# A change to a kernel

A Trainium2 kernel in raw Bass. Each change is traced through the code before it is run; then its result is given, and at the end why.

## The inputs

From the reference program:

~~~python
kernel_name = 'mk_xattn_ffn_d1_seqx_r8_339f2f'
~~~

The reference program's inputs, by name, type and shape:

~~~text
x: float32 [16, 56, 256]
ctx_2048: float32 [16, 1500, 256]
L0_xattn_q_w: float32 [256, 2048]
L0_xattn_q_b: float32 [2048]
L0_xattn_k_w: float32 [256, 2048]
L0_xattn_k_b: float32 [2048]
L0_xattn_v_w: float32 [256, 2048]
L0_xattn_v_b: float32 [2048]
L0_xattn_ki_w: float32 [256, 2048]
L0_xattn_ki_b: float32 [2048]
L0_xattn_vi_w: float32 [256, 2048]
L0_xattn_vi_b: float32 [2048]
L0_xattn_o_w: float32 [2048, 256]
L0_xattn_o_b: float32 [256]
L0_xattn_nq_s: float32 [2048]
L0_xattn_nkt_s: float32 [2048]
L0_xattn_nki_s: float32 [2048]
L0_ffn_router_w: float32 [32, 256]
L0_ffn_expert_bias: float32 [32]
L0_ffn_gate_w: float32 [32, 128, 256]
L0_ffn_up_w: float32 [32, 128, 256]
L0_ffn_down_w: float32 [32, 256, 128]
L0_ffn_shared_gate_w: float32 [128, 256]
L0_ffn_shared_up_w: float32 [128, 256]
L0_ffn_shared_down_w: float32 [256, 128]
~~~

## The kernel

This version passes the check below. Parts that the changes do not touch are left out, as marked.

~~~python
import concourse.bass as bass
from concourse import mybir
from contextlib import ExitStack
F32 = mybir.dt.float32
F32R = mybir.dt.float32r
ACT = mybir.ActivationFunctionType
ALU = mybir.AluOpType
ds = bass.ds
P = 128
B, S, DIM = 16, 56, 256
NC = DIM // P
N = B * S
H, D = 16, 128
INNER = H * D
N_IMG, L = 257, 1500
HS = H * S
HALF = HS // 2
IMG_TILES = -(-N_IMG // P)
TXT_TILES = -(-(L - N_IMG) // P)
TILES = IMG_TILES + TXT_TILES
ROWS = [min(P, N_IMG - P * t) for t in range(IMG_TILES)] + \
       [min(P, L - N_IMG - P * t) for t in range(TXT_TILES)]
LONE = IMG_TILES - 1
assert ROWS[LONE] == 1
# ... lines 25 to 30 stand in the diff
NTOK = N // TOK
EPS_RMS, EPS_LN = 1e-6, 1e-5
E, K_TOP, I = 32, 4, 128
ALPHA = 7.0
SMALL = {"qb": 0, "nq": 16, "kb": 32, "nk": 64, "vb": 96, "ob": 128, "end": 130}
STAGE_RING, CTX_RING, TWICE_RING, U_RING = 3, 4, 2, 2
RANK_RING = 4
GRAM, SC, SC_RING = 4, 5, 3
P_RING = 3
# ... lines 40 to 47 stand in the diff
def rank_slot(t):
    s = int(t >= IMG_TILES)
    start, end = (0, IMG_TILES) if s == 0 else (IMG_TILES, TILES)
    mine = lambda k: 2 * s + (k - start) % 2
# ... lines 52 to 57 stand in the diff
    if t == TILES - 1:
# ... lines 59 to 62 left out
def layer_norm(nc, ctx, tag, xT, keep, banks, sem):
    make, sem = sem, lambda n: make(f"{tag}_{n}")
    sums, centred, squared, var, var_eps, rstd, rstd_wide, done = [
        sem(n) for n in ("sums", "centred", "squared", "var", "var_eps", "rstd", "rstd_wide", "done")]
# ... lines 67 to 70 left out
    def tensor(pe, ones, ident, meanwhile=(lambda: None, lambda: None)):
        for half in range(2):
# ... lines 73 to 87 left out
        for i in range(NTOK):
            half, at = divmod(TOK * i, N // 2)
# ... lines 90 to 114 left out
def build(nc, xT_in, ctx_in, lone_in, qw_in, kw_in, kwb_in, vw_in, small_in, router_in, bias_in, ffn_in, out):
    ctx = ExitStack()
    with ctx:
        def sb(name, shape, dt=F32, stack=ctx):
            return stack.enter_context(nc.sbuf_tensor(name, shape, dt))
        def sem(name, stack=ctx):
            return stack.enter_context(nc.semaphore(name))
        probs_dram = nc.dram_tensor("probs_by_expert", [E, N], F32, kind="Internal").ap()
        psum = ctx.enter_context(nc.psum_tensor("psum", [P, 8, 512], F32))
        xT = sb("xT", [P, NC, N])
        ident = sb("ident", [P, P])
        ones = sb("ones", [P, P])
        minus_half = sb("minus_half", [P, 16])
        attn = ExitStack()
        with attn:
            small = sb("small", [P, SMALL["end"]], stack=attn)
            key_scale = sb("key_scale", [P, 2, H], stack=attn)
# ... lines 132 to 136 left out
            ones_r = sb("ones_r", [P, P], F32R, attn)
            zeros = sb("zeros", [P, 1], stack=attn)
# ... lines 139 to 147 left out
            with proj:
                x_high = sb("x_high", [P, NC, N], F32R, proj)
                x_low = sb("x_low", [P, NC, N], F32R, proj)
                bias_high = sb("bias_high", [P, BIAS_FLAT], F32R, proj)
                bias_low = sb("bias_low", [P, BIAS_FLAT], F32R, proj)
                square_w = sb("square_w", [P, H, 1 + 2 * H], F32R, proj)
                begun = prologue(nc, xT_in, kwb_in, small_in, psum, xT, ident, ones, minus_half, zeros, small, key_scale,
# ... lines 155 to 161 stand in the diff
        experts(nc, router_in, bias_in, ffn_in, out, probs_dram, psum, xT, ident, ones, minus_half)
def prologue(nc, xT_in, kwb_in, small_in, psum, xT, ident, ones, minus_half, zeros, small, key_scale, bias_high,
             bias_low, v_bias, x_high, x_low, gram_high, gram_low, lin_rows, lin_pick, ones_r, square_w):
    ctx = ExitStack()
    with ctx:
        sb = lambda n, s, dt=F32: ctx.enter_context(nc.sbuf_tensor(n, s, dt))
        spent = []
        def sem(n):
            spent.append(nc.alloc_semaphore(name=n))
            return spent[-1]
# ... lines 172 to 179 left out
        GRAM = 3
# ... lines 181 to 329 left out
def project(nc, qw_in, kw_in, psum, ident, minus_half, zeros, small, key_scale, bias_high, bias_low, x_high, x_low,
            square_w, u_dram, beta_dram, u_stage, u_raw, q_rms_wide, is_safe, u_stored, banks_set, first_tiles):
    ctx = ExitStack()
    with ctx:
        sb = lambda n, s, dt=F32: ctx.enter_context(nc.sbuf_tensor(n, s, dt))
        sem = lambda n: ctx.enter_context(nc.semaphore(n))
        LOADS, QRING, WRING = 4, 3, 2
        SUMS, BETA, ROWS_SQ = 4, 6, 1 + 2 * H
# ... lines 338 to 340 left out
        q_high, q_low = sb("q_high", [P, QRING, N], F32R), sb("q_low", [P, QRING, N], F32R)
# ... lines 342 to 374 left out
        bank = {unit: n % 4 for unit, n in place.items()}
        def emptied(unit):
            kind = unit[0]
# ... lines 378 to 386 left out
        def done(unit):
# ... lines 388 to 428 left out
        def sync_stores(sp, s, heads=range(H - U_RING, H)):
# ... lines 430 to 432 left out
        def tensor(pe):
# ... lines 434 to 486 left out
            at = claim(("flip",))
# ... lines 488 to 495 left out
            for half in range(2):
                at = claim(("wide", half))
# ... lines 498 to 505 left out
            at = claim(("flat",))
            pe.wait_ge(bound_step, 4)
            nc.tensor.matmul(psum[0:1, at, 0:TOK], bound_max[:, :], ident[0:TOK, 0:TOK], start=True, stop=True)\
                .then_inc(bound_flat, 1)
            pe.wait_ge(wk_split, H)
# ... lines 511 to 517 stand in the diff
                act.wait_ge(wq_loaded[h % LOADS], 16 * (h // LOADS + 1))
# ... lines 519 to 531 left out
            def take(h):
                bias = small[:, SMALL["qb"] + h:SMALL["qb"] + h + 1]
                if h >= QRING:
                    act.wait_ge(u_done, 8 * (h - QRING + 1))
                for half in range(2):
                    unit = ("q", h, half)
                    if h >= 1:
                        act.wait_ge(square_split, 2 * (h - 1) + half + 1)
                    act.wait_ge(q_done, done(unit))
                    src = psum[:, bank[unit], 0:HALF]
                    nc.scalar.activation(q_high[:, h % QRING, cols(half)], src, ACT.Identity, bias=bias)
                    nc.scalar.activation(q_square[:, cols(half)], src, ACT.Square, bias=bias)\
                        .then_inc(q_taken, 1)
# ... lines 545 to 577 left out
        def vector(dve):
# ... lines 579 to 591 left out
            def take(h):
                bias = small[:, SMALL["qb"] + h:SMALL["qb"] + h + 1]
                for half in range(2):
                    dve.wait_ge(q_taken, 2 * h + half + 1)
                    V.scalar_tensor_tensor(q_low[:, h % QRING, cols(half)], psum[:, bank["q", h, half], 0:HALF], bias,
                                           q_high[:, h % QRING, cols(half)].bitcast(F32), ALU.add, ALU.subtract)\
                        .then_inc(q_split, 1)
# ... lines 599 to 630 left out
            sums = psum[0:TOK, bank["flip",], 0:NTOK * ROWS_SQ].rearrange("p (i k) -> p i k", i=NTOK)
# ... lines 632 to 654 left out
        def gpsimd(gp):
# ... lines 656 to 667 left out
                    first_tiles[5](gp)
# ... lines 669 to 675 stand in the diff
    with ctx:
        sb = lambda n, s, dt=F32: ctx.enter_context(nc.sbuf_tensor(n, s, dt))
        spent = []
        def sem(n):
            spent.append(nc.alloc_semaphore(name=n))
            return spent[-1]
# ... lines 682 to 688 left out
        junk = sb("junk", [P, DIM + 1], mybir.dt.bfloat16)
# ... lines 690 to 696 stand in the diff
        lone_loaded = sem("lone_loaded")
        beta_again, first_split = sem("beta_again"), sem("first_split")
        ctx_loaded = [sem(f"ctx_loaded{i}") for i in range(STAGE_RING + 1)]
        ctx_high, ctx_low, stage_used = sem("ctx_high"), sem("ctx_low"), sem("stage_used")
        gram_done, norm_summed, key_norm = sem("gram_done"), sem("norm_summed"), sem("key_norm")
        def first_loads(sp):
            sp.dma_start(lone_keys[:, :], lone_in).then_inc(lone_loaded, 16)
            for t in range(PREP + 1):
                sp.dma_start(stage[:, t, :], ctx_in[t, :, :]).then_inc(ctx_loaded[t], 16)
# ... lines 706 to 730 left out
        def first_low(gp):
            nat = slice(DIM, 2 * DIM)
            for t in range(PREP):
# ... lines 734 to 737 left out
                nc.gpsimd.tensor_tensor(c_twice[:, t, 0:DIM], stage[:, t, nat], c_low[:, t, nat].bitcast(F32),
                                        ALU.add).then_inc(stage_used, 1)
# ... lines 740 to 744 left out
        o_raw = sb("o_raw", [P, 4, HS])
        lone_probs = sb("lone_probs", [P, 2, HALF])
        lone_terms = sb("lone_terms", [P, 2, HALF])
# ... lines 748 to 755 stand in the diff
        O = 0
# ... lines 757 to 767 stand in the diff
        max_twice = flat[:, 2 * HS:2 * HS + DIM + 1]
        at = 2 * HS + DIM + 1
        max_ms, max_root, max_inverse = [flat[:, at + TILES * i:at + TILES * (i + 1)] for i in range(3)]
# ... lines 771 to 786 left out
        lone_step, lone_summed, lone_high_ready, lone_split = (
            sem("lone_step"), sem("lone_summed"), sem("lone_high_ready"), sem("lone_split"))
        u_scaled, u_high_ready, u_split = sem("u_scaled"), sem("u_high_ready"), sem("u_split")
# ... lines 790 to 799 stand in the diff
            back, k = before(t, CTX_RING)
            return AVERAGES * (it - back) + averaged(2 * k + 1) + CREDIT["av_done"]
# ... lines 802 to 809 left out
        def cols_of(half):
# ... lines 811 to 816 stand in the diff
        @block.sync
        def _(sp):
            def load_tile(it, t):
                back, k = before(t, STAGE_RING)
                sp.wait_ge(stage_used, TILES * (it - back) + k + 1 + CREDIT["stage_used"])
# ... lines 822 to 825 left out
            def load_u(it, s, signal):
                load_rms(it, s, signal)
                for r in (2 * s, 2 * s + 1):
                    sp.dma_start(u_raw[:, r, :].rearrange("p (h q) -> p h q", h=H),
                                 u_dram[:, :, r, ds(S * it, S)].rearrange("h p q -> p h q")).then_inc(signal, 16)
            def stored(s):
                for x in u_stored:
                    sp.wait_ge(x, 16 * (H // U_RING + s))
# ... lines 834 to 852 stand in the diff
                sp.dma_start(recip_wide[:, s, :], recip_dram[ds(2 * it + s, 1), :].rearrange("a n -> (a n)")
                             .partition_broadcast(P)).then_inc(recip_loaded, 16)
            def store_o(it, s):
                sp.wait_ge(o_scaled, 4 * it + 2 * s + 2 + CREDIT["o_scaled"])
# ... lines 857 to 869 left out
            def maxima(it):
# ... lines 871 to 876 left out
                    sp.wait_ge(max_tile_done, TILES * it + t + CREDIT["max_tile_done"])
# ... lines 878 to 880 left out
                sp.dma_start(negative_dram[ds(it, 1), :, :].rearrange("a k n -> n (a k)"), negative.bitcast(F32),
                             allow_slow_non_contiguous=True)\
                    .then_inc(max_listed, 16)
                sp.dma_start(inverse_dram[ds(TILES * it, TILES), :, :].rearrange("t r n -> n t r"),
                             inverse.bitcast(F32),
                             allow_slow_non_contiguous=True)\
                    .then_inc(max_listed, 16)
# ... lines 888 to 910 stand in the diff
                    if not safe:
                        load_negative(it, IMAGE)
                        load_rank(it, 0)
                    for t in range(TILES):
# ... lines 915 to 934 left out
                        if has_next and t == 6:
                            last = (2 * IMG_TILES - 1) % SC_RING
                            sp.wait_ge(seeded[last], PER_BANK[last] * it + 2 * IMG_TILES // SC_RING)
                            load_beta(it + 1, IMAGE)
                        if has_next and t == 7:
                            sp.wait_ge(u_split, 4 * it + 4)
                            if safe and not has_prev:
                                stored(TEXT)
                            load_u(it + 1, TEXT, u_loaded[TEXT])
# ... lines 944 to 958 stand in the diff
            project_sync(sp)
# ... lines 960 to 973 left out
            with sp.Else():
                for s in range(2):
                    sp.sem_inc(u_loaded[s], 48)
                batches(sp, body_of(True), tail)
        @block.tensor
# ... lines 979 to 985 stand in the diff
                nc.tensor.matmul(out, high, rlow, start=False, stop=False, **kw)
                return nc.tensor.matmul(out, low, rhigh, start=False, stop=stop, **kw)
            def gram_products(k, s):
                for c in range(NC):
                    for i, part in enumerate((gram_high, gram_low)):
                        nc.tensor.matmul(psum[:, GRAM, 0:WB], c_high[:, k, c * P:(c + 1) * P],
                                         part[:, s, c, :], start=c == 0 and i == 0, stop=False)
                return nc.tensor.matmul(psum[:, GRAM, 0:WB], lin_pick[:, :], lin_rows[:, s, :], start=False, stop=True)
            def gram(it, t):
# ... lines 995 to 1001 stand in the diff
                if t in (0, IMG_TILES):
                    pe.wait_ge(u_split, 4 * it + 2 * s + half + 1)
                if t == LONE:
                    pe.wait_ge(lone_split, 2 * it + half + 1 + CREDIT["lone_split"])
                elif half == 0:
                    pe.wait_ge(ctx_low, TILES * it + t + 1)
                pe.wait_ge(seeded[u % SC_RING], PER_BANK[u % SC_RING] * it + u // SC_RING + 1)
                out = psum[:, bank_of(u), 0:HALF]
                if t == LONE:
                    for part in (lone_high, lone_low):
                        last = nc.tensor.matmul(out, ones_r[:, :], part[:, half, :], start=False, stop=True,
                                                skip_group_check=True)
                else:
                    for c in range(NC):
                        w = slice(c * P, (c + 1) * P)
                        last = three(out, c_high[:, k, w], c_low[:, k, w], u_high[:, 2 * s + c, cols],
                                     u_low[:, 2 * s + c, cols], False, True, skip_group_check=True)
                if not safe:
                    i = rank_slot(t)[0]
                    if half == 0:
                        of_slot = [x for x in range(TILES) if rank_slot(x)[0] == i]
                        pe.wait_ge(rank_loaded[i], 16 * (len(of_slot) * it + of_slot.index(t) + 1))
                    if t in (0, IMG_TILES):
# ... lines 1025 to 1030 stand in the diff
                k, n = slot(t, CTX_RING), ROWS[t]
                if t == LONE:
                    return
                pe.wait_ge(probs_split, UNITS * it + u + 1 + CREDIT["probs_split"])
                first, last_tile = t in (0, IMG_TILES), t in (LONE - 1, TILES - 1)
                if t == 0:
                    pe.wait_ge(o_copied, 2 * it + half - 1 + CREDIT["o_copied"])
                for c in range(NC):
                    w = slice(DIM + c * P, DIM + (c + 1) * P)
# ... lines 1040 to 1074 stand in the diff
                        if has_prev:
# ... lines 1076 to 1084 stand in the diff
                    s = int(t >= IMG_TILES)
                    pe.wait_ge(max_low, TILES * it + t + 1)
                    pe.wait_ge(max_tile_done, TILES * it + t + CREDIT["max_tile_done"])
# ... lines 1088 to 1095 left out
                pe.wait_ge(max_tile_done, TILES * (it + 1) + CREDIT["max_tile_done"])
# ... lines 1097 to 1111 left out
        @block.scalar
# ... lines 1113 to 1119 stand in the diff
                k, st = slot(t, CTX_RING), slot(t, STAGE_RING)
# ... lines 1121 to 1124 left out
                copy(c_high[:, k, :], stage[:, st, :]).then_inc(ctx_high, 1)
            def split_u(it, s, half):
# ... lines 1127 to 1130 left out
                copy(u_high[:, 2 * s:2 * s + 2, cols], u_raw[:, 2 * s:2 * s + 2, cols]).then_inc(u_high_ready, 1)
            def exponentials(it, u):
                t, half = divmod(u, 2)
                act.wait_ge(scores_done, UNITS * it + u + 1 + CREDIT["scores_done"])
                if half == 0:
# ... lines 1136 to 1141 stand in the diff
                out = lone_probs[:, half, :] if t == LONE else src
                nc.scalar.activation(out, src, ACT.Exp, scale=key_rms[:, t:t + 1]).then_inc(exp_done, 1)
            def split_lone(it, half):
                act.wait_ge(lone_summed, 2 * it + half + 1)
                act.wait_ge(scores_done, UNITS * (it - 1) + 2 * LONE + half + 1 + CREDIT["scores_done"])
                copy(lone_high[:, half, :], lone_terms[:, half, :]).then_inc(lone_high_ready, 1)
            def copy_o(it, half):
# ... lines 1149 to 1167 stand in the diff
                        split_lone(it, step - 1)
                    if has_prev:
# ... lines 1170 to 1179 stand in the diff
                        split_u(it, TEXT, TEXT_SPLIT.index(step))
                    if has_next and step in IMAGE_SPLIT:
                        split_u(it + 1, IMAGE, IMAGE_SPLIT.index(step))
# ... lines 1183 to 1191 stand in the diff
                for t in range(TILES):
                    act.wait_ge(max_loaded, 16 * (TILES * it + t + 1))
                    act.wait_ge(max_scores, TILES * it + t + CREDIT["max_scores"])
                    copy(c_high[:, MAX_SLOT, :], stage[:, MAX_SLOT, :]).then_inc(max_high, 1)
                act.wait_ge(max_scores, TILES * (it + 1) + CREDIT["max_scores"])
# ... lines 1197 to 1201 left out
        @block.vector
# ... lines 1203 to 1209 stand in the diff
            def sub(out, a, b):
                return nc.vector.tensor_tensor(out, a, b, ALU.subtract)
            def probs_of(u):
                return lone_probs[:, u % 2, :] if u // 2 == LONE else psum[:, bank_of(u), 0:HALF]
# ... lines 1214 to 1219 stand in the diff
                    .then_inc(seeded[u % SC_RING], 1)
            def seed_after(it, u, has_next):
# ... lines 1222 to 1233 left out
            def split_probs(it, u):
# ... lines 1235 to 1241 left out
                dve.wait_ge(av_done, AVERAGES * it + averaged(u - 2) + CREDIT["av_done"])
                dve.wait_ge(o_stored[IMAGE], 32 * it + CREDIT["o_stored"])
                for c in range(NC):
                    last = nc.vector.scalar_tensor_tensor(
                        o_raw[:, c, cols_of(half)], lone_probs[:, half, :], lone_row[:, c:c + 1],
                        psum[:, O + 2 * half + c, 0:HALF], ALU.mult, ALU.add)
                last.then_inc(probs_split, 1)
# ... lines 1249 to 1271 stand in the diff
                dve.wait_ge(lone_split, n - 1 + CREDIT["lone_split"])
                nc.vector.tensor_scalar(terms, u_raw[:, 0, cols_of(half)], lone_keys[:, ds(NC * it, 1)], None, ALU.mult)\
                    .then_inc(lone_step, 1)
                dve.wait_ge(lone_step, n + 1)
# ... lines 1276 to 1322 stand in the diff
                dve.wait_ge(max_u_high, it + 1)
                sub(u_low[:, :, :], u_raw[:, :, :], u_high[:, :, :].bitcast(F32)).then_inc(max_u_split, 1)
# ... lines 1325 to 1340 left out
                    dve.wait_ge(max_tile_done, T + CREDIT["max_tile_done"])
# ... lines 1342 to 1387 left out
        def _(gp):
            gp.sem_inc(stage_used, CREDIT["stage_used"])
            gp.sem_inc(o_scaled, CREDIT["o_scaled"])
            gp.sem_inc(lone_split, CREDIT["lone_split"])
# ... lines 1392 to 1412 left out
            def scale_rows(s, heads, rms):
                at = u_raw[:, 2 * s:2 * s + 2, heads.start * S:heads.stop * S].rearrange("p r (h q) -> p r h q", q=S)
# ... lines 1415 to 1423 left out
            def first_rows(heads, n):
                at = slice(heads.start * S, heads.stop * S)
# ... lines 1426 to 1441 left out
            def scale_o(it, s, half):
# ... lines 1443 to 1449 left out
                at = o_raw[:, 2 * s:2 * s + 2, cols]
# ... lines 1451 to 1513 left out
def outputs(nc, vw_in, psum, xT, zeros, small, v_bias, o_dram, spent):
    ctx = ExitStack()
    with ctx:
        sb = lambda n, s, dt=F32: ctx.enter_context(nc.sbuf_tensor(n, s, dt))
        sem = lambda n: ctx.enter_context(nc.semaphore(n))
# ... lines 1519 to 1582 left out
        def _(act):
# ... lines 1584 to 1595 left out
            def take(n):
                h = n // 2
                act.wait_ge(v_done, n + 1)
                if n >= RING:
                    act.wait_ge(y_done, n - RING + 1)
                nc.scalar.activation(v_high[:, n % RING, :], psum[:, V_BANK + n % 4, 0:HALF], ACT.Identity,
                                     bias=v_bias[:, h:h + 1]).then_inc(v_high_ready, 1)
# ... lines 1603 to 1613 left out
        def _(dve):
# ... lines 1615 to 1624 left out
            def take(n):
                h = n // 2
                dve.wait_ge(v_high_ready, n + 1)
                V.scalar_tensor_tensor(v_low[:, n % RING, :], psum[:, V_BANK + n % 4, 0:HALF], v_bias[:, h:h + 1],
                                       v_high[:, n % RING, :].bitcast(F32), ALU.add, ALU.subtract).then_inc(v_split, 1)
# ... lines 1630 to 1639 left out
            for half in range(2):
                dve.wait_ge(y_done, 2 * (H - 1) + half + 1)
                for c in range(NC):
                    at = xT[:, c, half * HALF:(half + 1) * HALF]
# ... lines 1644 to 1657 left out
def experts(nc, router_in, bias_in, ffn_in, out, probs_dram, psum, xT, ident, ones, minus_half):
    ctx = ExitStack()
    with ctx:
        sb = lambda n, s, dt=F32: ctx.enter_context(nc.sbuf_tensor(n, s, dt))
        sem = lambda n: ctx.enter_context(nc.semaphore(n))
        RT = N // P
# ... lines 1664 to 1668 left out
        x_high, x_low = sb("ffn_x_high", [P, NC, N], F32R), sb("ffn_x_low", [P, NC, N], F32R)
        router = sb("router", [P, NC, E])
        e_bias = sb("e_bias", [P, E])
        logit, absolute, u, w, lnw, big, small, mask, score = [
# ... lines 1673 to 1676 left out
        p_sum, p_rec = sb("chosen_sum", [P, RT]), sb("chosen_rec", [P, RT])
# ... lines 1678 to 1985 left out
    by_head = lambda w: w.reshape(NC, P, H, D).transpose(2, 1, 0, 3).reshape(H, P, DIM)
    flipped = lambda w: w.reshape(DIM, H, D).transpose(1, 2, 0)
    row = lambda v: v.reshape(H, D).T
    small = np.concatenate([row(g["q_b"]), row(g["nq_s"]), row(g["ki_b"]), row(g["k_b"]), row(g["nki_s"]),
                            row(g["nkt_s"]), row(g["vi_b"]), row(g["v_b"]), g["o_b"].reshape(NC, P).T], axis=1)
    up_T = lambda w: w.reshape(-1, I, NC, P).transpose(0, 3, 2, 1).reshape(-1, P, DIM)
    ffn = np.zeros((E + 3, P, 3 * DIM), np.float32)
    for at, gate, up, down in ((slice(1, E + 1), f["gate_w"], f["up_w"], f["down_w"]),
                               (slice(0, 1), f["shared_gate_w"][None], f["shared_up_w"][None],
                                f["shared_down_w"][None])):
# ... lines 1996 to 2017 left out
~~~

## The check

Each version is built for the chip and then run in the instruction-level simulator with its race detector on. The run must end, and the outputs must be finite and agree with the reference within bounds. A version can fail by a data race, a semaphore race, a deadlock, NaN or inf, wrong values, a read of memory that it has not written, or a refusal by the build. The simulator fills memory that was never written with NaN and refuses most reads of bytes that still belong to an earlier tile. The race detector takes semaphore waits and drains, with what follows from them, as order. Queue order serves between TensorE's matmuls and transposes, except in the row-tile case below; on another engine it does not order a compute instruction's write after an earlier compute instruction's read, whatever the distance. It also counts as data races, when nothing orders them, two engines on one PSUM bank and 32-partition quadrant, reads included; two matmuls from different row tiles of one tiling mode into one bank and quadrant; and two Pool instructions in which different Q7 cores both read or both write the same 16 partitions, the cores being counted from each operand's start partition. A wait on an engine's compute instruction covers its earlier compute instructions. Most reads of SBUF or PSUM bytes last written under another tensor's name are refused, padding included.

## Change 1, to the kernel above

~~~diff
--- before.py
+++ after.py
@@ -25,6 +25,7 @@
 PREP = 2
 UNITS = 2 * TILES
 AVERAGES = UNITS - 2
+ADDS = AVERAGES
 TOK = 112
 WB = DIM + 2
 BIAS_FLAT = (2 * H + 2) * H
@@ -40,8 +41,8 @@
 PER_BANK = [len(range(b, UNITS, SC_RING)) for b in range(SC_RING)]
 SAFE_SCORE = 74.0
 CREDIT = {"scores_done": UNITS, "av_done": AVERAGES, "exp_done": 2, "probs_split": 2, "sum_added": 3,
-          "sum_split": 4, "stage_used": TILES, "o_copied": 2, "recip_ready": 2, "o_scaled": 4, "norm_summed": 3,
-          "lone_split": 2, "max_tile_done": 1, "sum_wide": 2, "sum_copied": 1, "max_scores": 1, "max_listed": 16, "sums_stored": 32,
+          "stage_used": TILES, "o_copied": 2, "recip_ready": 2, "o_scaled": 4, "norm_summed": 3,
+          "lone_split": 2, "max_tile_done": 1, "max_scores": 1, "max_listed": 16, "lone_listed": 32,
           "recip_stored": 32, "o_stored": 16}
 def slot(t, ring):
     return t % ring if t < TILES - 1 else ring
@@ -52,6 +53,8 @@
     return mine(t), (0, t - 2) if t - 2 >= start else (1, max(k for k in range(start, end) if mine(k) == mine(t)))
 def averaged(u):
     return u + 1 - min(max(u + 1 - 2 * LONE, 0), 2)
+def added(u):
+    return averaged(u)
 def probs_slot(u):
     return (averaged(u) - 1) % P_RING
 def before(t, ring):
@@ -155,7 +158,7 @@
                                  bias_high, bias_low, v_bias, x_high, x_low, gram_high, gram_low, lin_rows, lin_pick,
                                  ones_r, square_w)
                 by_head = [x[:, 0:2 * H * H].rearrange("p (h k) -> p h k", h=H) for x in (bias_high, bias_low)]
-                spent = attend(nc, ctx_in, lone_in, qw_in, kw_in, psum, ident, minus_half, zeros, small, key_scale, *by_head,
+                spent = attend(nc, ctx_in, lone_in, qw_in, kw_in, psum, ident, ones, minus_half, zeros, small, key_scale, *by_head,
                                x_high, x_low, square_w, gram_high, gram_low, lin_rows, lin_pick, ones_r, u_dram,
                                beta_dram, o_dram, u_stage, u_raw, q_rms_wide, is_safe, u_stored, begun)
             outputs(nc, vw_in, psum, xT, zeros, small, v_bias, o_dram, spent)
@@ -511,7 +514,7 @@
             absorb(H - 1, range(4))
             pe.wait_ge(beta_ready, 1)
             for b in range(SC, SC + SC_RING):
-                nc.tensor.matmul(psum[:, b, 0:HALF], q_high[:, 0, 0:P], q_high[:, 0, 0:HALF], start=True, stop=True)\
+                nc.tensor.matmul(psum[:, b, :], q_high[:, 0, 0:P], q_high[:, 0, 0:512], start=True, stop=True)\
                     .then_inc(banks_set, 1)
         def scalar(act):
             def weights_q(h):
@@ -669,7 +672,7 @@
             gp.wait_ge(q_ms_ready, 1)
             nc.gpsimd.tensor_tensor(q_rms[:, :], q_ms[:, :], minus_half[0:TOK, 0:NTOK], ALU.pow).then_inc(q_rms_ready, 1)
     return (sync, sync_stores, tensor, scalar, vector, gpsimd), judged, wide_copied, first_stored, beta_stored
-def attend(nc, ctx_in, lone_in, qw_in, kw_in, psum, ident, minus_half, zeros, small, key_scale, bias_high, bias_low, x_high,
+def attend(nc, ctx_in, lone_in, qw_in, kw_in, psum, ident, ones, minus_half, zeros, small, key_scale, bias_high, bias_low, x_high,
            x_low, square_w, gram_high, gram_low, lin_rows, lin_pick, ones_r, u_dram, beta_dram, o_dram, u_stage, u_raw,
            q_rms_wide, is_safe, u_stored, begun):
     ctx = ExitStack()
@@ -690,7 +693,8 @@
         lone_row = sb("lone_row", [P, NC])
         lone_keys = sb("lone_keys", [P, B * NC])
         key_ms, key_rms = sb("key_ms", [P, TILES]), sb("key_rms", [P, TILES])
-        sum_cols, recip_cols = sb("sum_cols", [TOK, 2, NTOK]), sb("recip_cols", [TOK, 2, NTOK])
+        sum_cols, recip_cols = sb("sum_cols", [TOK, NTOK]), sb("recip_cols", [TOK, 2, NTOK])
+        lone_cols = sb("lone_cols", [TOK, NTOK])
         banks_set, start_ready = sem("banks_set"), sem("start_ready")
         beta_rows = beta_dram.rearrange("(h s) n -> s h n", s=2)
         beta_loaded = [sem("beta_image_loaded"), sem("beta_text_loaded")]
@@ -748,8 +752,6 @@
         lone_high, lone_low = [x_high[:, i, :].rearrange("p (h n) -> p h n", h=2) for i in range(2)]
         p_high, p_low = sb("p_high", [P, P_RING, HALF], F32R), sb("p_low", [P, P_RING, HALF], F32R)
         p_sum = sb("p_sum", [P, 4, HALF])
-        p_sum_high, p_sum_low = sb("p_sum_high", [P, 2, HALF], F32R), sb("p_sum_low", [P, 2, HALF], F32R)
-        sum_row = sb("sum_row", [1, 4, HALF])
         recip_wide = sb("recip_wide", [P, 2, HS])
         rank_rows = sb("rank_rows", [P, 2, HS], F32R)
         rank_w = sb("rank_w", [P, RANK_RING, P], F32R)
@@ -757,11 +759,9 @@
         IMAGE, TEXT = 0, 1
         TEXT_SPLIT, IMAGE_SPLIT = (1, 3), (10, 12)
         LONE_TERMS, LONE_HIGH, LONE_LOW = (12, 14), (14, 16), (17, 19)
-        TEXT_SUM_SPLIT, TEXT_SUMS, TEXT_RECIP = (1, 2), (3, 5), 10
-        IMAGE_SUM_SPLIT, IMAGE_SUMS, IMAGE_RECIP = (7, 8), (9, 11), 16
+        TEXT_SUMS, IMAGE_SUMS = 2, 8
         inverse_dram = nc.dram_tensor("inverse_rms", [B * TILES, 2, P], F32, kind="Internal").ap()
         negative_dram = nc.dram_tensor("negative_maxima", [B, 2 * HS // P, P], F32, kind="Internal").ap()
-        sums_dram = nc.dram_tensor("sums", [2 * B, HS], F32, kind="Internal").ap()
         recip_dram = nc.dram_tensor("reciprocals", [2 * B, HS], F32, kind="Internal").ap()
         flat = o_raw[:, :, :].rearrange("p r n -> p (r n)")
         max_run = flat[:, 0:2 * HS].rearrange("p (s n) -> p s n", s=4)
@@ -790,10 +790,9 @@
         seeded = [sem(f"seeded{b}") for b in range(SC_RING)]
         scores_done, exp_done, probs_split, av_done = (
             sem("scores_done"), sem("exp_done"), sem("probs_split"), sem("av_done"))
-        sum_added, sum_high_ready, sum_split, sum_wide, sum_copied = (
-            sem("sum_added"), sem("sum_high_ready"), sem("sum_split"), sem("sum_wide"), sem("sum_copied"))
-        sums_stored, sums_loaded, recip_ready, recip_stored, recip_loaded = (
-            sem("sums_stored"), sem("sums_loaded"), sem("recip_ready"), sem("recip_stored"), sem("recip_loaded"))
+        sum_added, last_zeroed, last_sums, lone_listed, lone_counted = (
+            sem("sum_added"), sem("last_zeroed"), sem("last_sums"), sem("lone_listed"), sem("lone_counted"))
+        recip_ready, recip_stored, recip_loaded = sem("recip_ready"), sem("recip_stored"), sem("recip_loaded")
         o_copied, o_scaled = sem("o_copied"), sem("o_scaled")
         block = ctx.enter_context(nc.Block())
         def last_unit_of_buffer(it, t):
@@ -811,6 +810,8 @@
             return slice(half * HALF, (half + 1) * HALF)
         def bank_of(u):
             return SC + u % SC_RING
+        def sums_of(s):
+            return psum[0:TOK, bank_of((IMAGE_SUMS, TEXT_SUMS)[s]), HALF:HALF + NTOK]
         def unsafe(eng):
             eng.wait_ge(judged, 1)
             return eng.value_load(is_safe[0:1, 0:1], min_val=0, max_val=1) == 0
@@ -834,19 +835,16 @@
             def load_beta(it, s):
                 sp.dma_start(beta_wide[:, s, :].rearrange("p (h q) -> p h q", h=H),
                              beta_rows[s, :, ds(S * it, S)].partition_broadcast(P)).then_inc(beta_loaded[s], 16)
-            def store_sums(it, s):
-                sp.wait_ge(sum_copied, 4 * it + 2 * s + 2 + CREDIT["sum_copied"])
-                sp.dma_start(sums_dram[ds(2 * it + s, 1), :], sum_row[0:1, 2 * s:2 * s + 2, :]
-                             .rearrange("o a n -> o (a n)")).then_inc(sums_stored, 16)
-            def load_sums(it, s):
-                sp.wait_ge(sums_stored, 16 * (2 * it + s + 1) + CREDIT["sums_stored"])
-                sp.wait_ge(recip_ready, 2 * it + s - 1 + CREDIT["recip_ready"])
-                sp.dma_start(sum_cols[:, s, :], sums_dram[ds(2 * it + s, 1), :].rearrange("a (p i) -> p (a i)", i=NTOK))\
-                    .then_inc(sums_loaded, 16)
+            def list_lone(it):
+                sp.wait_ge(exp_done, UNITS * it + 2 * LONE + 2 + CREDIT["exp_done"])
+                for half in range(2):
+                    sp.dma_start(lone_cols[:, NTOK // 2 * half:NTOK // 2 * (half + 1)],
+                                 lone_probs[0:1, half, :].rearrange("o (p i) -> o p i", i=NTOK // 2))\
+                        .then_inc(lone_listed, 16)
             def store_reciprocals(it, s):
                 sp.wait_ge(recip_ready, 2 * it + s + 1 + CREDIT["recip_ready"])
-                sp.dma_start(recip_dram[ds(2 * it + s, 1), :].rearrange("a (p i) -> p (a i)", i=NTOK),
-                             recip_cols[:, s, :]).then_inc(recip_stored, 16)
+                sp.dma_start(recip_dram[ds(2 * it + s, 1), :].rearrange("a (g p i) -> p (a g) i", g=2, i=NTOK // 2),
+                             recip_cols[:, s, :].rearrange("p (g i) -> p g i", g=2)).then_inc(recip_stored, 16)
             def load_reciprocals(it, s):
                 sp.wait_ge(recip_stored, 16 * (2 * it + s + 1) + CREDIT["recip_stored"])
                 sp.wait_ge(o_scaled, 4 * (it - 1) + 2 * s + 2 + CREDIT["o_scaled"])
@@ -888,23 +886,17 @@
             def set_end(it, t, has_prev):
                 if has_prev and t == 1:
                     store_o(it - 1, IMAGE)
+                if has_prev and t == 4:
+                    store_reciprocals(it - 1, TEXT)
                 if has_prev and t == 5:
-                    store_sums(it - 1, TEXT)
-                if has_prev and t == 6:
-                    load_sums(it - 1, TEXT)
-                if has_prev and t == 8:
-                    store_reciprocals(it - 1, TEXT)
-                if has_prev and t == 9:
                     load_reciprocals(it - 1, TEXT)
                 if has_prev and t == 12:
                     store_o(it - 1, TEXT)
+                if t == 4:
+                    list_lone(it)
+                if t == 7:
+                    store_reciprocals(it, IMAGE)
                 if t == 8:
-                    store_sums(it, IMAGE)
-                if t == 9:
-                    load_sums(it, IMAGE)
-                if t == 10:
-                    store_reciprocals(it, IMAGE)
-                if t == 11:
                     load_reciprocals(it, IMAGE)
             def body_of(safe):
                 def body(it, has_prev, has_next):
@@ -944,15 +936,13 @@
                 return body
             def tail(it):
                 store_o(it - 1, IMAGE)
-                store_sums(it - 1, TEXT)
-                load_sums(it - 1, TEXT)
                 store_reciprocals(it - 1, TEXT)
                 load_reciprocals(it - 1, TEXT)
                 store_o(it - 1, TEXT)
                 for s in range(2):
                     sp.wait_ge(o_stored[s], 32 * B + CREDIT["o_stored"])
             sp.sem_inc(max_listed, CREDIT["max_listed"])
-            sp.sem_inc(sums_stored, CREDIT["sums_stored"])
+            sp.sem_inc(lone_listed, CREDIT["lone_listed"])
             sp.sem_inc(recip_stored, CREDIT["recip_stored"])
             for s in range(2):
                 sp.sem_inc(o_stored[s], CREDIT["o_stored"])
@@ -979,7 +969,6 @@
         def _(pe):
             pe.sem_inc(scores_done, CREDIT["scores_done"])
             pe.sem_inc(av_done, CREDIT["av_done"])
-            pe.sem_inc(sum_wide, CREDIT["sum_wide"])
             pe.sem_inc(max_scores, CREDIT["max_scores"])
             def three(out, high, low, rhigh, rlow, start, stop, **kw):
                 nc.tensor.matmul(out, high, rhigh, start=start, stop=False, **kw)
@@ -995,7 +984,7 @@
                 pe.wait_ge(ctx_high, TILES * it + t + 1)
                 pe.wait_ge(norm_summed, TILES * it + t + CREDIT["norm_summed"])
                 gram_products(slot(t, CTX_RING), int(t >= IMG_TILES)).then_inc(gram_done, 1)
-            def scores(it, u, safe):
+            def scores(it, u, safe, has_prev):
                 t, half = divmod(u, 2)
                 s, k = int(t >= IMG_TILES), slot(t, CTX_RING)
                 cols = cols_of(half)
@@ -1025,6 +1014,10 @@
                         pe.wait_ge(negative_loaded[s], 32 * (it + 1))
                     last = nc.tensor.matmul(out, rank_w[:, i, :], rank_rows[:, s, cols], start=False, stop=True,
                                             skip_group_check=True)
+                if u == TEXT_SUMS and has_prev:
+                    last = sums(it - 1, TEXT)
+                if u == IMAGE_SUMS:
+                    last = sums(it, IMAGE)
                 last.then_inc(scores_done, 1)
             def average(it, u):
                 t, half = divmod(u, 2)
@@ -1040,35 +1033,24 @@
                     last = three(psum[:, O + 2 * half + c, 0:HALF], c_high[0:n, k, w], c_low[0:n, k, w],
                                  p_high[0:n, probs_slot(u), :], p_low[0:n, probs_slot(u), :], first, last_tile)
                 last.then_inc(av_done, 1)
-            def sums(it, s, half, grams):
-                n = 4 * it + 2 * s + half
-                pe.wait_ge(sum_split, n + 1 + CREDIT["sum_split"])
-                pe.wait_ge(sum_copied, n + CREDIT["sum_copied"])
-                pe.wait_ge(norm_summed, grams + CREDIT["norm_summed"])
-                nc.tensor.matmul(psum[:, GRAM, 0:HALF], ones_r[:, :], p_sum_high[:, half, :], start=True, stop=False)
-                nc.tensor.matmul(psum[:, GRAM, 0:HALF], ones_r[:, :], p_sum_low[:, half, :], start=False, stop=True)\
-                    .then_inc(sum_wide, 1)
+            def sums(it, s):
+                last = 2 * (LONE if s == 0 else TILES) - 1
+                pe.wait_ge(sum_added, ADDS * it + added(last) + CREDIT["sum_added"])
+                for half in range(2):
+                    parts = p_sum[:, 2 * s + half, :].rearrange("p (n i) -> p i n", i=NTOK // 2)
+                    for i in range(NTOK // 2):
+                        at = NTOK // 2 * half + i
+                        done = nc.tensor.matmul(sums_of(s)[:, at:at + 1], parts[:, i, :], ones[:, 0:1], start=False,
+                                                stop=True, skip_group_check=True)
+                return done
             def carried(it, step):
                 if step < 2:
                     average(it - 1, UNITS - 2 + step)
-            def text_sums(it, step, grams):
-                if step in TEXT_SUMS:
-                    sums(it - 1, TEXT, TEXT_SUMS.index(step), grams)
-            def sums_left(it, step, has_prev):
-                if (has_prev and step - 1 in TEXT_SUMS) or step - 1 in IMAGE_SUMS:
-                    issued = len([x for x in TEXT_SUMS + IMAGE_SUMS if x < step])
-                    pe.wait_ge(sum_copied, 4 * it - 2 + issued + CREDIT["sum_copied"])
             def body_of(safe):
                 def body(it, has_prev, has_next):
                     for step in range(UNITS):
-                        scores(it, step, safe)
-                        grams = TILES * it + step // 2 + 2
-                        if has_prev:
-                            text_sums(it, step, grams)
-                        if step in IMAGE_SUMS:
-                            sums(it, IMAGE, IMAGE_SUMS.index(step), grams)
+                        scores(it, step, safe, has_prev)
                         if step % 2 == 0:
-                            sums_left(it, step, has_prev)
                             gram(*ahead(it, step // 2 + 1))
                         if step >= 2:
                             average(it, step - 2)
@@ -1076,9 +1058,10 @@
                             carried(it, step)
                 return body
             def tail(it):
-                for step in range(TEXT_SUMS[1] + 1):
+                for step in range(2):
                     carried(it, step)
-                    text_sums(it, step, TILES * it + 1)
+                pe.wait_ge(last_zeroed, 1)
+                sums(it - 1, TEXT).then_inc(last_sums, 1)
             def maxima(it):
                 pe.wait_ge(max_u_split, it + 1)
                 for t in range(TILES):
@@ -1113,7 +1096,6 @@
         def _(act):
             act.sem_inc(exp_done, CREDIT["exp_done"])
             act.sem_inc(o_copied, CREDIT["o_copied"])
-            act.sem_inc(sum_copied, CREDIT["sum_copied"])
             def copy(out, in_, **kw):
                 return nc.scalar.activation(out, in_, ACT.Copy, **kw)
             def prepare(it, t):
@@ -1136,6 +1118,8 @@
                     act.wait_ge(key_norm, TILES * it + t + 1)
                 if t != LONE:
                     act.wait_ge(av_done, AVERAGES * it + averaged(u) - P_RING + CREDIT["av_done"])
+                elif half == 0:
+                    act.wait_ge(lone_listed, 32 * it + CREDIT["lone_listed"])
                 src = psum[:, bank_of(u), 0:HALF]
                 if t != LONE:
                     nc.scalar.activation(p_high[:, probs_slot(u), :], src, ACT.Exp, scale=key_rms[:, t:t + 1])
@@ -1149,19 +1133,11 @@
                 act.wait_ge(av_done, AVERAGES * it + averaged(UNITS - 2 + half) + CREDIT["av_done"])
                 act.wait_ge(o_stored[TEXT], 32 * it + CREDIT["o_stored"])
                 copy(o_raw[:, 2:4, cols_of(half)], psum[:, O + 2 * half:O + 2 * half + 2, 0:HALF]).then_inc(o_copied, 1)
-            def copy_sum(it, s, half):
-                n = 4 * it + 2 * s + half
-                act.wait_ge(sum_wide, n + 1 + CREDIT["sum_wide"])
-                act.wait_ge(sums_stored, 16 * (2 * it + s - 1) + CREDIT["sums_stored"])
-                copy(sum_row[0:1, 2 * s + half, :], psum[0:1, GRAM, 0:HALF]).then_inc(sum_copied, 1)
             def carried(it, step):
                 if step == 0:
                     exponentials(it - 1, UNITS - 1)
                 if step in (1, 2):
                     copy_o(it - 1, step - 1)
-            def text_sums(it, step):
-                if step - 1 in TEXT_SUMS:
-                    copy_sum(it - 1, TEXT, TEXT_SUMS.index(step - 1))
             def body(it, has_prev, has_next):
                 for step in range(UNITS):
                     if not has_prev and step in (1, 2):
@@ -1170,10 +1146,6 @@
                         carried(it, step)
                     if step >= 1:
                         exponentials(it, step - 1)
-                    if has_prev:
-                        text_sums(it, step)
-                    if step - 1 in IMAGE_SUMS:
-                        copy_sum(it, IMAGE, IMAGE_SUMS.index(step - 1))
                     if step % 2 == 0:
                         prepare(*ahead(it, step // 2 + PREP))
                     if step in TEXT_SPLIT:
@@ -1183,9 +1155,8 @@
                     if has_next and step in LONE_HIGH:
                         split_lone(it + 1, LONE_HIGH.index(step))
             def tail(it):
-                for step in range(TEXT_SUMS[1] + 2):
+                for step in range(3):
                     carried(it, step)
-                    text_sums(it, step)
             def maxima(it):
                 act.wait_ge(max_u_scaled, 2 * (it + 1))
                 copy(u_high[:, :, :], u_raw[:, :, :]).then_inc(max_u_high, 1)
@@ -1203,7 +1174,6 @@
         def _(dve):
             dve.sem_inc(probs_split, CREDIT["probs_split"])
             dve.sem_inc(sum_added, CREDIT["sum_added"])
-            dve.sem_inc(sum_split, CREDIT["sum_split"])
             dve.sem_inc(recip_ready, CREDIT["recip_ready"])
             dve.sem_inc(norm_summed, CREDIT["norm_summed"])
             dve.sem_inc(max_tile_done, CREDIT["max_tile_done"])
@@ -1214,6 +1184,8 @@
             def seed(it, u):
                 t, half = divmod(u, 2)
                 s = int(t >= IMG_TILES)
+                if u in (TEXT_SUMS, IMAGE_SUMS):
+                    nc.vector.memset(psum[0:TOK, bank_of(u), HALF:HALF + NTOK], 0.0)
                 if u in (UNITS % SC_RING, 2 * IMG_TILES):
                     dve.wait_ge(beta_loaded[s], 16 * (it + 1))
                 nc.vector.tensor_copy(psum[:, bank_of(u), 0:HALF], beta_wide[:, s, cols_of(half)])\
@@ -1249,23 +1221,15 @@
             def add(it, u):
                 t, half = divmod(u, 2)
                 s, n = int(t >= IMG_TILES), ROWS[t]
+                if t == LONE:
+                    return
                 part, total = probs_of(u)[0:n], p_sum[0:n, 2 * s + half, :]
                 if t in (0, IMG_TILES):
-                    dve.wait_ge(sum_split, 4 * (it - 1) + 2 * s + half + 1 + CREDIT["sum_split"])
-                    added = nc.vector.tensor_copy(total, part)
+                    done = nc.vector.tensor_copy(total, part)
                 else:
-                    dve.wait_ge(sum_added, UNITS * it + u - 1 + CREDIT["sum_added"])
-                    added = nc.vector.tensor_tensor(total, part, total, ALU.add)
-                added.then_inc(sum_added, 1)
-            def split_sum(it, s, half):
-                last = 2 * (IMG_TILES if s == 0 else TILES) - 2 + half
-                n = 4 * it + 2 * s + half
-                dve.wait_ge(sum_added, UNITS * it + last + 1 + CREDIT["sum_added"])
-                dve.wait_ge(sum_wide, n - 1 + CREDIT["sum_wide"])
-                nc.vector.tensor_copy(p_sum_high[:, half, :], p_sum[:, 2 * s + half, :]).then_inc(sum_high_ready, 1)
-                dve.wait_ge(sum_high_ready, n + 1)
-                sub(p_sum_low[:, half, :], p_sum[:, 2 * s + half, :], p_sum_high[:, half, :].bitcast(F32))\
-                    .then_inc(sum_split, 1)
+                    dve.wait_ge(sum_added, ADDS * it + added(u) - 2 + CREDIT["sum_added"])
+                    done = nc.vector.tensor_tensor(total, part, total, ALU.add)
+                done.then_inc(sum_added, 1)
             def terms_of_lone(it, half):
                 n, terms = 2 * it + half, lone_terms[:, half, :]
                 dve.wait_ge(u_scaled, 4 * it + half + 1)
@@ -1276,47 +1240,45 @@
                 nc.vector.scalar_tensor_tensor(terms, u_raw[:, 1, cols_of(half)], lone_keys[:, ds(NC * it + 1, 1)],
                                                terms, ALU.mult, ALU.add).then_inc(lone_summed, 1)
             def reciprocals(it, s):
-                m = 2 * it + s
-                dve.wait_ge(sums_loaded, 16 * (m + 1))
+                m, sums = 2 * it + s, sums_of(s)
+                if s == 0:
+                    dve.wait_ge(lone_listed, 32 * (it + 1) + CREDIT["lone_listed"])
+                    nc.vector.tensor_tensor(sum_cols[:, :], sums, lone_cols[:, :], ALU.add).then_inc(lone_counted, 1)
+                    dve.wait_ge(lone_counted, it + 1)
+                    sums = sum_cols[:, :]
                 dve.wait_ge(recip_stored, 16 * (m - 1) + CREDIT["recip_stored"])
-                nc.vector.reciprocal(recip_cols[:, s, :], sum_cols[:, s, :]).then_inc(recip_ready, 1)
-            def carried(it, step):
-                if step in TEXT_SUM_SPLIT:
-                    split_sum(it - 1, TEXT, TEXT_SUM_SPLIT.index(step))
-                if step == TEXT_RECIP:
-                    reciprocals(it - 1, TEXT)
-            def take(it, u, has_next):
+                nc.vector.reciprocal(recip_cols[:, s, :], sums).then_inc(recip_ready, 1)
+            def take(it, u, has_prev, has_next):
                 if u // 2 == LONE:
                     dve.wait_ge(exp_done, UNITS * it + u + 1 + CREDIT["exp_done"])
                     seed_after(it, u, has_next)
                 split_probs(it, u)
                 add(it, u)
+                if u == TEXT_SUMS and has_prev:
+                    reciprocals(it - 1, TEXT)
+                if u == IMAGE_SUMS:
+                    reciprocals(it, IMAGE)
                 if u // 2 != LONE and (has_next or u + SC_RING < UNITS):
-                    dve.wait_ge(sum_added, UNITS * it + u + 1 + CREDIT["sum_added"])
+                    dve.wait_ge(sum_added, ADDS * it + added(u) + CREDIT["sum_added"])
                     seed_after(it, u, has_next)
             def body(it, has_prev, has_next):
                 for step in range(UNITS):
                     if has_prev and step == 0:
-                        take(it - 1, UNITS - 1, True)
-                    norms_first = step % 2 == 0 and (step + 1 in TEXT_SUMS + IMAGE_SUMS or step == 2 * LONE + 2)
+                        take(it - 1, UNITS - 1, True, True)
+                    norms_first = step == 2 * LONE + 2
                     if norms_first:
                         norm(*ahead(it, step // 2 + 1))
                     if step >= 1:
-                        take(it, step - 1, has_next)
+                        take(it, step - 1, has_prev, has_next)
                     if step % 2 == 0 and not norms_first:
                         norm(*ahead(it, step // 2 + 1))
-                    if has_prev:
-                        carried(it, step)
-                    if step in IMAGE_SUM_SPLIT:
-                        split_sum(it, IMAGE, IMAGE_SUM_SPLIT.index(step))
-                    if step == IMAGE_RECIP:
-                        reciprocals(it, IMAGE)
                     if has_next and step in LONE_TERMS:
                         terms_of_lone(it + 1, LONE_TERMS.index(step))
             def tail(it):
-                take(it - 1, UNITS - 1, False)
-                for step in range(TEXT_RECIP + 1):
-                    carried(it, step)
+                take(it - 1, UNITS - 1, True, False)
+                nc.vector.memset(sums_of(TEXT), 0.0).then_inc(last_zeroed, 1)
+                dve.wait_ge(last_sums, 1)
+                reciprocals(it - 1, TEXT)
             def maxima(it):
                 MAX_STEPS = 4
                 nat = slice(DIM, 2 * DIM)
~~~

### Trace

1. Hunks in order.
 - `ADDS = AVERAGES`; credits for `sum_split`, `sum_wide`, `sum_copied`, `sums_stored` go, `lone_listed` 32 comes; `added(u)` equals `averaged(u)`.
 - `ones` is passed to `attend`.
 - The `banks_set` matmuls widen to 512 columns of banks 5, 6, 7.
 - `sum_cols` loses its set axis; `lone_cols` [112, 8] is new; `p_sum_high`, `p_sum_low`, `sum_row`, `sums_dram` go.
 - Constants `TEXT_SUMS = 2`, `IMAGE_SUMS = 8`; semaphores `last_zeroed`, `last_sums`, `lone_listed`, `lone_counted`.
 - `sums_of(s)`: `psum[0:112, bank, 448:456]`.
 - SP: `list_lone`, a regrouped `store_reciprocals`, a new `set_end` schedule, tail.
 - PE: sums ride inside `scores`; `sums` is rewritten; tail.
 - ACT: `lone_listed` wait; sum copies removed.
 - DVE: a memset in `seed`; `add` skips LONE; `reciprocals`, `take`, `body`, `tail` change.

2. Numbers. N_IMG=257 gives IMG_TILES=3, LONE=2; 1243 text rows give 10 tiles, so TILES=13, UNITS=26, AVERAGES=24. HALF=448, N=896, NTOK=8. `averaged(u)`: u=3 gives 4; u=4 gives 5-1=4; u=5 gives 6-2=4; u=6 gives 5; u=25 gives 24. Units 4 and 5 add nothing, which matches the early return. Banks: `bank_of(2)`=5+2=7, `bank_of(8)`=7. Both sums areas lie in bank 7, columns 448 to 455, inside 512.

3. Are the has_written bits set on columns 448:456? The `banks_set` matmul writes `psum[:, b, :]` from `q_high[:, 0, 0:512]`; q_high rows have 896 columns, so the operand is legal and takes 512 columns, one bank. Its `start=True` clears and sets the whole bank. In the batches all later matmuls in banks 5 to 7 have `start=False`: scores call `three(..., False, True)`, lone, rank and sums likewise. Bits stay set, so sums accumulate on the memset zero. In the unsafe branch `maxima` uses PSUM banks through omitted lines; whether those start groups in bank 7 is not visible, though the old scheme equally needed its 448 columns seeded. Columns 448 to 455 would be cleared together with the rest by a `start=True` there, and a clear bit lets the first sums matmul overwrite and set per column and quadrant, onto an area meant to be zero. Each column receives exactly one matmul, so the sum is right either way.

4. Is q_high 0:512 safe? It reads slot 0 in both halves; both are written for head 15 (15 % 3 = 0). ACT wrote halves before `absorb(H - 1, ...)` used them, and the wait there covers both.

5. Matmul operands. `parts[:, i, :]` is p_sum [128, 112] with step 4: (p n i) with i=4 gives n=112. Stationary K=128, M=112; moving `ones[:, 0:1]` F32, N=1. Output [112, 1]. Both operands are plain F32, as in `psum[0:1, at, 0:TOK], bound_max, ident`. Are the p_sum rows all finite? Text tile 3 has 128 rows, the first write covers all; tile 12 has 91 rows, adding to 0:91. Image tile 0 has 128 rows. So all 128 partitions hold written sums. `ones` values: `ones` is [P,P] F32 set in the prologue; its value is not printed. In `layer_norm` and `experts` it is handed on under the same name, along with `ident`; `ones_r` has the same name in F32R and was used for plain sums. `ones` could be 1.0 or a scaled constant; the name says 1.0.

6. Index mapping. Column `4*half + i`, row n holds query `448*half + 4n + i`. `list_lone` puts `lone_probs[0, half, 4p+i]` in `lone_cols[p, 4*half+i]`: consistent. `lone_probs` is the exponential from `ones_r` over 128 rows, so every partition holds the same lone probability; row 0 suffices. `store_reciprocals`: DRAM `(g p i) -> p (a g) i` with g=2, i=4 gives p=112 at 448g+4p+i; the source viewed `p g i` agrees. The grouping `(a g)` with a=1 outer and stride 896 against g stride 448: size-1 merges are usual, and the old text used `(a i)` with a=1 too.

7. When does DVE zero the area, and against which accesses? Seed of unit 2 for it+1 comes from `seed_after(it, u)` at u+3 beyond: unit 25 -> 28 = unit 2 of the next trip. Is it right that sequence in bank 7 is 2, 5, 8, 11, 14, 17, 20, 23, then 2 next? 26 % 3 = 2, so PER_BANK is 9, 9, 8; the next unit in a bank after 23 would be unit 2 (2 % 3 = 2). `seed_after` is omitted; the condition `u + SC_RING < UNITS` and the wait in `seed` on `UNITS % SC_RING` = 2 for the first beta use show the next trip is not simply u+3. With units 23, 24, 25 the banks are 7, 5, 6; next units 2, 0, 1. So after unit 23, unit 2 is seeded, the first seed of trip it+1, which fits `u in (2, 6)`.

8. Is the sum for TEXT read before bank 7 is reseeded? TEXT sums of it-1 ride at unit 2 of trip it, area zeroed with the seed of unit 2 (after take of 23). Sums need `sum_added` for unit 25 of it-1. In the DVE body, step 0 takes 25 of it-1, before anything needing scores of unit 2; no cycle there. Then `take(it, 2)` waits through `split_probs`, then calls `reciprocals(it-1, TEXT)` before `seed_after(it, 2)` seeds unit 5. Unit 5 seeds only columns 0:448, so the area is kept; unit 8's seed, after take(5), memsets again.

9. IMAGE. Unit 8 sums wait `24*it + added(3 since last = 2*2-1 = 3)` = 24it+4 plus 3. Adds of units 0 to 3 count 4. The add of unit 3 comes at DVE step 4; no cycle. The credit of 3: is `sum_added` for the trip's first adds safe? `added(u) - 2`: u=2 waits 24it+1+3, that is after unit 0's add, right; u=8 waits for 7-2=5, unit 6, right.

10. p_sum reuse. `tensor_copy` into p_sum IMAGE at trip it+1 unit 0 overwrites bytes PE read in sums(it, IMAGE) at unit 8 of trip it; the DVE passed scores_done of unit 8 through exp_done, or through split_probs. For LONE, TEXT: unit 6 of trip it overwrites TEXT sums read by PE at unit 2, whose `scores_done` follows the sums matmuls. The `scores_done` increment now lies on the last sums matmul; PE completes in order. DVE's take(2) needs exp of unit 2, which waits scores_done. So ordered before unit 6.

11. PSUM bank 7 conflicts. DVE `memset` in `seed` precedes the tensor_copy under the same preceding waits: the bank's earlier reader is ACT's Exp and the DVE's own add. At take(u) of LONE the `exp_done` wait comes first. For u=5 (LONE), `seed_after(it, 5)` seeds unit 8 with the memset after exp_done of unit 5. Same-engine: the memset at u=8 writes the area DVE's `reciprocals(it-1, TEXT)` read at take(2). 

12. Does anything order that read before the memset, given that queue order on this engine does not? After `reciprocals`, take(2) seeds unit 5, whose `seeded` increment covers earlier DVE instructions. PE's unit 5 waits on it, ACT's Exp waits on `scores_done`, and take(5) waits on `exp_done` of unit 5 before `seed_after`. Closed. For IMAGE, read at take(8), the same chain through units 11 to 23 precedes the memset for the next unit 2.

13. Tail. DVE takes unit 25, memsets bank 7 and increments `last_zeroed`; unit 23's Exp was waited on earlier, and PE touches bank 7 next only after `pe.wait_ge(last_zeroed, 1)`. DVE reads after `last_sums`, carried by the last matmul. No trip-end seed of unit 2 occurs with `has_next` false, so the tail memset is needed and present.

14. `lone_listed`. Trip 0: ACT waits 32, met by credit; SP waits `exp_done` 26it+6+2, that is unit 5; DVE waits 64, both DMAs in full. Trip 1: ACT waits 64 before rewriting `lone_probs`. Two DMAs share the semaphore, but each wait asks for the full total, so the Trainium skill's warning about mixed counts in the DMA page does not bite. Rewriting `lone_cols` in trip 1 follows `exp_done`, which follows `seeded` signals after the DVE read. `sum_cols` to the reciprocal: `lone_counted` waits it+1.

15. Deadlock. DVE take(8) needs `list_lone` at SP t=4; SP there needs take(2) and Exp 5, both earlier than unit 8. SP at t=7 needs take(8), t=8 its store. PE unit 2 waits for DVE's step 0, the sums of unit 8 for DVE's step 4. DVE step 8's norm needs PE's gram after unit 8, and unit 8 needs add 3 and the seed from take(5), both before DVE step 8. Removing `sum_wide` and `sum_copied` also removes their GRAM-bank use, so the norms need no reordering there. The unprinted load lines of SP cannot be traced; no printed wait closes a cycle.

16. `recip_ready`, `recip_stored`: order stays TEXT of it-1, then IMAGE of it; reciprocal m waits 16(m-1)+32, so store m-2 is complete. Counts agree.

17. Shapes. In `list_lone` the destination is [112, 4] and the source [1, 112, 4] from one partition. Element counts agree (448), and the source takes its partition from dim 0 with free steps inside the row, which the SBUF page of the Trainium skill allows. Whether the builder demands equal ranks is not shown; this remains a small risk.

18. Weighing: no certain fault. The riskiest new access is the accumulation into bank 7, columns 448 to 455, beside scores; it is closed by the 512-column `banks_set` matmul, the memset covered by `seeded`, and `scores_done` carried by the last sums matmul. The residual risks are the builder's view of the `list_lone` shapes and the unprinted SP lines. The forecast is a pass.

Verdict before the run: it passes the check (chance of passing: 73 in 100).

### Result

The version passed the check. It also gave the right result on a Trainium2 chip.

## Why change 1 passed

A near version failed with a data race:

~~~text
PsumBankConflict: PSUM bank conflict (core 0): DVE READ(psum) and the earlier PE WRITE(psum) both use PSUM bank 4, partitions 0-31, and nothing orders them: the earlier instruction is PE instruction #1074 and engine DVE is only synchronized with PE instructions through #1064.
Prior Instruction I-5026 :  PE Matmult out=[dt.float32@psum_set+2309:[[4096, 112], [1, 1]]] in=[dt.float32@ones_set:[[128, 128], [1, 1]], dt.float32@p_sum_set+3:[[1792, 128], [4, 112]]] start_tensor_calc=True stop_tensor_calc=True tile_size=(128, 128) tile_position=(0, 0)  update:S[sums_done]++1
[cut]
~~~

From that version to this one (the hunks that bear on the fault; 11 others are left out):

~~~diff
--- before.py
+++ after.py
@@ -760,6 +760,5 @@
         TEXT_SPLIT, IMAGE_SPLIT = (1, 3), (10, 12)
         LONE_TERMS, LONE_HIGH, LONE_LOW = (12, 14), (14, 16), (17, 19)
-        TEXT_SUMS, TEXT_RECIP = (2, 3), 5
-        IMAGE_SUMS, IMAGE_RECIP = (7, 9), 11
+        TEXT_SUMS, IMAGE_SUMS = 2, 8
         inverse_dram = nc.dram_tensor("inverse_rms", [B * TILES, 2, P], F32, kind="Internal").ap()
         negative_dram = nc.dram_tensor("negative_maxima", [B, 2 * HS // P, P], F32, kind="Internal").ap()
@@ -813,5 +812,5 @@
             return SC + u % SC_RING
         def sums_of(s):
-            return psum[0:TOK, GRAM, WB + NTOK * s:WB + NTOK * (s + 1)]
+            return psum[0:TOK, bank_of((IMAGE_SUMS, TEXT_SUMS)[s]), HALF:HALF + NTOK]
         def unsafe(eng):
             eng.wait_ge(judged, 1)
@@ -1018,4 +1015,8 @@
                     last = nc.tensor.matmul(out, rank_w[:, i, :], rank_rows[:, s, cols], start=False, stop=True,
                                             skip_group_check=True)
+                if u == TEXT_SUMS and has_prev:
+                    last = sums(it - 1, TEXT)
+                if u == IMAGE_SUMS:
+                    last = sums(it, IMAGE)
                 last.then_inc(scores_done, 1)
             def average(it, u):
@@ -1033,27 +1034,21 @@
                                  p_high[0:n, probs_slot(u), :], p_low[0:n, probs_slot(u), :], first, last_tile)
                 last.then_inc(av_done, 1)
-            def sums(it, s, half):
-                last = 2 * (LONE if s == 0 else TILES) - 2 + half
+            def sums(it, s):
+                last = 2 * (LONE if s == 0 else TILES) - 1
                 pe.wait_ge(sum_added, ADDS * it + added(last) + CREDIT["sum_added"])
-                pe.wait_ge(recip_ready, 2 * it + s - 1 + CREDIT["recip_ready"])
-                parts = p_sum[:, 2 * s + half, :].rearrange("p (n i) -> p i n", i=NTOK // 2)
-                for i in range(NTOK // 2):
-                    at = NTOK // 2 * half + i
-                    done = nc.tensor.matmul(sums_of(s)[:, at:at + 1], parts[:, i, :], ones[:, 0:1], start=True, stop=True)
-                done.then_inc(sums_done, 1)
+                for half in range(2):
+                    parts = p_sum[:, 2 * s + half, :].rearrange("p (n i) -> p i n", i=NTOK // 2)
+                    for i in range(NTOK // 2):
+                        at = NTOK // 2 * half + i
+                        done = nc.tensor.matmul(sums_of(s)[:, at:at + 1], parts[:, i, :], ones[:, 0:1], start=False,
+                                                stop=True, skip_group_check=True)
+                return done
             def carried(it, step):
                 if step < 2:
                     average(it - 1, UNITS - 2 + step)
-            def text_sums(it, step):
-                if step in TEXT_SUMS:
-                    sums(it - 1, TEXT, TEXT_SUMS.index(step))
             def body_of(safe):
                 def body(it, has_prev, has_next):
                     for step in range(UNITS):
-                        scores(it, step, safe)
-                        if has_prev:
-                            text_sums(it, step)
-                        if step in IMAGE_SUMS:
-                            sums(it, IMAGE, IMAGE_SUMS.index(step))
+                        scores(it, step, safe, has_prev)
                         if step % 2 == 0:
                             gram(*ahead(it, step // 2 + 1))
@@ -1189,4 +1185,6 @@
                 t, half = divmod(u, 2)
                 s = int(t >= IMG_TILES)
+                if u in (TEXT_SUMS, IMAGE_SUMS):
+                    nc.vector.memset(psum[0:TOK, bank_of(u), HALF:HALF + NTOK], 0.0)
                 if u in (UNITS % SC_RING, 2 * IMG_TILES):
                     dve.wait_ge(beta_loaded[s], 16 * (it + 1))
@@ -1253,8 +1249,5 @@
                 dve.wait_ge(recip_stored, 16 * (m - 1) + CREDIT["recip_stored"])
                 nc.vector.reciprocal(recip_cols[:, s, :], sums).then_inc(recip_ready, 1)
-            def carried(it, step):
-                if step == TEXT_RECIP:
-                    reciprocals(it - 1, TEXT)
-            def take(it, u, has_next):
+            def take(it, u, has_prev, has_next):
                 if u // 2 == LONE:
                     dve.wait_ge(exp_done, UNITS * it + u + 1 + CREDIT["exp_done"])
~~~

The riskiest place is the new sums area, which PE writes and DVE reads. It now lies in bank 7, columns 448 to 455, at `bank_of(2)` and `bank_of(8)`. `last = sums(...)` puts `scores_done` on the last sums matmul. ACT waits for it in `exponentials`, and DVE's `take` goes through that unit's probabilities before `reciprocals`. DVE's memset of the area precedes the `seeded` increment that PE waits on. So the bank passes from DVE to PE to ACT to DVE.

In the near version the area lay in GRAM, bank 4, at `WB + NTOK * s`. The message names `psum_set+2309` = 4·512 + 261, which is WB 258 plus column 3: IMAGE, half 0, issued at step 7. After the gram of step 6 come, on the safe path, six score matmuls and four sums matmuls, ten in all, which matches #1064 to #1074. So DVE was ordered through the gram only. Likely its read is `norm`, still reading the Gram result in bank 4; the message does not name that instruction. The `norm_summed` wait stood in the next gram, not before `sums`.

The deciding rule comes from the message and the PSUM page: two engines on one bank and quadrant collide whatever the columns. The sums matmuls change from `start=True` in the near version to `start=False`, so they do not clear the bits that the seeded scores in bank 7 rely on; the 512-column `banks_set` matmul sets the bits of the area too, so the sums add onto the memset zero.

The trace in hindsight. The forecast was right. Steps 10 to 12 decided it: `scores_done` rides on the last sums matmul, and the `seeded`–`exp_done` chain orders DVE's read before its memset.

Step 7 is false at "unit 25 -> 28 = unit 2": unit 25 is in bank 6, unit 2 in bank 7. The same step then gives the right predecessor, unit 23. Step 8 is false at "unit 8's seed, after take(5)": for the LONE unit `seed_after` runs inside `take`, before `split_probs`; step 11 has it right.

Steps 3, 4, 5, 10 and 15 lean on left-out lines (`maxima`, the `absorb` wait, the value of `ones`, the wait in `split_probs`, SP loads). The pass settles the `list_lone` shapes of step 17 and shows no fault from the rest on the runs made.

To carry over. When results move into unused columns of a PSUM bank, check that every other engine's access to that bank and quadrant is ordered with the new write, disjoint columns included; placing the write under a semaphore the bank's readers already wait on closes it here.
